# A change to a kernel

A Trainium2 kernel in Tile for eight cores. Each change is traced through the code before it is run; then its result is given, and at the end why.

## The inputs

From the reference program:

~~~python
kernel_name = 'mk_decoder_preln_d1_seqx_r4_88b04d'
~~~

The reference program's inputs, by name, type and shape, before any split over the cores:

~~~text
x: bfloat16 [4, 512, 256]
ctx_1024: bfloat16 [4, 1601, 256]
L0_attn_wq: bfloat16 [256, 256]
L0_attn_bq: bfloat16 [256]
L0_attn_wk: bfloat16 [256, 256]
L0_attn_bk: bfloat16 [256]
L0_attn_wv: bfloat16 [256, 256]
L0_attn_bv: bfloat16 [256]
L0_attn_wo: bfloat16 [256, 256]
L0_attn_bo: bfloat16 [256]
L0_attn_gamma: bfloat16 [256]
L0_attn_beta: bfloat16 [256]
L0_xattn_Wq: bfloat16 [256, 256]
L0_xattn_Wk: bfloat16 [256, 256]
L0_xattn_Wv: bfloat16 [256, 256]
L0_xattn_Wo: bfloat16 [256, 256]
L0_ffn_gate_w: bfloat16 [8, 256]
L0_ffn_w1: bfloat16 [8, 256, 256]
L0_ffn_b1: bfloat16 [8, 256]
L0_ffn_w2: bfloat16 [8, 256, 256]
L0_ffn_b2: bfloat16 [8, 256]
L0_ffn_w3: bfloat16 [8, 256, 256]
L0_ffn_b3: bfloat16 [8, 256]
L0_ffn_sw1: bfloat16 [512, 256]
L0_ffn_sw2: bfloat16 [512, 256]
L0_ffn_sw3: bfloat16 [256, 512]
~~~

## The kernel

This version passes the check below. Parts that the changes do not touch are left out, as marked.

~~~python
import numpy as np
import ml_dtypes
import concourse.bass as bass
from concourse import mybir
AF = mybir.ActivationFunctionType
ALU = mybir.AluOpType
AX = mybir.AxisListType
BF = mybir.dt.bfloat16
F32 = mybir.dt.float32
I32 = mybir.dt.int32
ET = mybir.EngineType
WARM = 8
FORCE = False
NK = 1601
NKT = 13
def input_shard_spec():
    return {
        "x": (("core_a", "core_b"), "hbm", None),
        "ctx_1024": (("core_a", "core_b"), None, None),
    }
def kernel(tc, ins, outs):
    nc = tc.nc
    mm = nc.tensor.matmul
    def const(name, arr):
        return nc.inline_tensor(np.ascontiguousarray(arr).astype(ml_dtypes.bfloat16), name=name)
# ... lines 26 to 34 left out
        sel_np[r, r, :] = 1.0
    c_sel = const("c_sel", sel_np)
    from contextlib import ExitStack
    with ExitStack() as es:
        es.enter_context(tc.manual_schedule(engines={ET.PE, ET.Activation, ET.DVE, ET.Pool}))
        cp = es.enter_context(tc.sbuf_pool(name="cp", bufs=1))
        wk = es.enter_context(tc.sbuf_pool(name="wk", bufs=2))
        pp = es.enter_context(tc.sbuf_pool(name="pp", bufs=6))
        psS = es.enter_context(tc.psum_pool(name="psS", bufs=2))
        psA = es.enter_context(tc.psum_pool(name="psA", bufs=1))
        psM = es.enter_context(tc.psum_pool(name="psM", bufs=3))
        def T(shape, dt, name):
            return cp.tile(shape, dt, name=name)
        x_sb = T([128, 2, 256], BF, "x_sb")
        xv = ins["x"][0].rearrange("(n p) d -> p n d", p=128)
        nc.sync.dma_start(out=x_sb[:, 0, :], in_=xv[:, 0, :])
        warm = T([128, 512], BF, "warm")
        nc.vector.memset(warm[:], 0.0)
        mhalf = T([128, 2], F32, "mhalf")
        nc.gpsimd.memset(mhalf[:], -0.5)
        cst_t = T([128, 272], BF, "cst")
        nc.scalar.dma_start(out=cst_t[:], in_=c_cst[:, :])
        ident = cst_t[:, 0:128]
        S4 = cst_t[0:4, 128:256]
        parm = cst_t[:, 256:264]
        wq = T([128, 2, 256], BF, "wq")
        wkk = T([128, 2, 256], BF, "wkk")
        wv = T([128, 2, 256], BF, "wv")
        bqx = T([128, 256], BF, "bqx")
        bkx = T([128, 256], BF, "bkx")
        bvr = T([4, 64], BF, "bvr")
        sel = T([128, 16, 128], BF, "sel")
        wo = T([64, 4, 256], BF, "wo")
        ones1 = T([128, 128], BF, "ones1")
        nc.gpsimd.memset(bkx[:], 0.0)
        nc.gpsimd.memset(bqx[:], 0.0)
        nc.vector.memset(ones1[:], 0.0)
        nc.vector.memset(ones1[0:1, :], 1.0)
        pad = {}
        for nm in ("k0", "q0", "k1", "q1"):
# ... lines 75 to 78 left out
        for t, nm in ((bkx, "L0_attn_bk"), (bqx, "L0_attn_bq")):
            nc.gpsimd.dma_start(out=t[0:1, :], in_=ins[nm][:].rearrange("(o d) -> o d", o=1))
        nc.scalar.dma_start(out=wv[:], in_=ins["L0_attn_wv"][:, :].rearrange("(k p) e -> p k e", p=128))
        nc.sync.dma_start(out=x_sb[:, 1, :], in_=xv[:, 1, :])
        nc.scalar.dma_start(out=bvr[:], in_=ins["L0_attn_bv"][:].rearrange("(j r) -> j r", j=4))
        nc.scalar.preload_act_table(AF.Exp)
        def tload(name, src, rows, cols):
            t = T([128, cols // 128, rows], BF, name)
            nc.sync.dma_start_transpose(out=t[:], in_=src)
            return t
        WT = {}
# ... lines 90 to 101 left out
        for t, nm in ((bo, "L0_attn_bo"), (gam, "L0_attn_gamma"), (bet, "L0_attn_beta")):
# ... lines 103 to 106 left out
        b2x = T([128, 256], BF, "b2x")
        b3 = T([128, 8, 256], BF, "b3")
        nc.sync.dma_start(out=gw[:], in_=ins["L0_ffn_gate_w"][:, :])
        nc.sync.dma_start(out=b1[:], in_=ins["L0_ffn_b1"][:, :].partition_broadcast(128))
        nc.sync.dma_start(out=b3[:], in_=ins["L0_ffn_b3"][:, :].partition_broadcast(128))
        sw1T = tload("sw1T", ins["L0_ffn_sw1"][:, :], 512, 256)
        sw2T = tload("sw2T", ins["L0_ffn_sw2"][:, :], 512, 256)
# ... lines 114 to 117 left out
        def busy(n, pool=None, tag="m"):
            pw = (pool or psM).tile([128, 512], F32, name=f"pw{n}", tag=tag)
            for _ in range(n):
                mm(pw[:], lhsT=warm[:, 0:128], rhs=warm[:], start=True, stop=True)
        busy(11)
        def drain(g):
            for _ in g:
                pass
        def fl2(ap):
            return ap.rearrange("p j t -> p (j t)")
        def fl3(ap):
            return ap.rearrange("p a j t -> p (a j t)")
        def ln_scale(stats_srcs, tag, own=""):
            n = len(stats_srcs)
            st = wk.tile([128, n, 6], F32, name="st" + tag, tag=f"st{n}{own}")
            mv = wk.tile([128, n, 2], F32, name="mv" + tag, tag=f"mv{n}{own}")
            for i, s in enumerate(stats_srcs):
                nc.vector.bn_stats(st[:, i, :], s)
            for i in range(n):
                nc.vector.bn_aggr(mv[:, i, :], st[:, i, :])
            ve = wk.tile([128, n], F32, name="ve" + tag, tag=f"ve{n}{own}")
            nc.vector.tensor_scalar(ve[:], mv[:, :, 1], 1e-5, None, ALU.add)
            rs = wk.tile([128, n], F32, name="rs" + tag, tag=f"rs{n}{own}")
            nc.gpsimd.tensor_tensor(rs[:], ve[:], mhalf[:, 0:n], ALU.pow)
            return mv, rs
        def layernorm(dst, src, tag):
            mv, rs = ln_scale([src], tag)
            nc.vector.tensor_scalar(dst, src, mv[:, 0, 0:1], rs[:, 0:1], ALU.subtract, ALU.mult)
        spare = [psM, "m"]
        def bank(shape, dt, name):
            return spare[0].tile(shape, dt, name=name, tag=spare[1])
        def transpose2(src_bf, name, tag="tr"):
            pt = bank([128, 2, 128], BF, "pt" + name)
            for k in range(2):
                nc.tensor.transpose(pt[:, k, :], src_bf[:, k * 128 : (k + 1) * 128], ident)
            o = wk.tile([128, 2, 128], BF, name="tr" + name, tag=tag)
            nc.vector.tensor_copy(o[:], pt[:])
            return o
        z1 = T([128, 2, 256], BF, "z1")
        zT = T([128, 2, 2, 128], BF, "zT")
        Qs = T([128, 2, 4, 4, 32], BF, "Qs")
        Ks = T([128, 2, 4, 4, 32], BF, "Ks")
# ... lines 160 to 162 left out
        KT = T([128, 2, NK], BF, "KT")
        nc.vector.memset(Qb[:, 0, :, :], 0.0)
        parmf = T([128, 8], F32, "parmf")
        def zself(t):
            mv, rs = ln_scale([x_sb[:, t, :]], f"a{t}")
            return lambda: nc.vector.tensor_scalar(z1[:, t, :], x_sb[:, t, :], mv[:, 0, 0:1], rs[:, 0:1], ALU.subtract, ALU.mult)
        def ztself(t):
            pt = psM.tile([128, 2, 128], BF, name=f"pz{t}", tag="m")
            for k in range(2):
                nc.tensor.transpose(pt[:, k, :], z1[:, t, k * 128 : (k + 1) * 128], ident)
            nc.vector.tensor_copy(zT[:, :, t, :], pt[:])
        def proj_self(t, nm, pool, tag, copy):
            w, bx = (wkk, bkx) if nm == "k" else (wq, bqx)
            pq = pool.tile([128, 4, 4, 16], F32, name=f"pq{nm}{t}", tag=tag)
            pqf = pq[:].rearrange("p j a d -> p (j a d)")
            for k in range(2):
                mm(pqf, lhsT=zT[:, k, t, :], rhs=w[:, k, :], start=(k == 0), stop=False)
            mm(pqf, lhsT=ones1[:], rhs=bx[:], start=False, stop=True)
            copy(pad[f"{nm}{t}"][:, :, :, 0:16], pq[:].rearrange("p j a d -> p a j d"))
        def turn_self(t, nm):
            dst = Ks if nm == "k" else Qs
            nc.vector.transpose(dst[:, t, :, :, :].rearrange("p a j t -> p (a j t)"), pad[f"{nm}{t}"][:].rearrange("p a j t -> p (a j t)"))
        def mask_self(t):
            for b in range(4):
                nc.vector.tensor_copy(Qb[32 * b : 32 * b + 32, t, b, :], fl3(Qs[32 * b : 32 * b + 32, t, :, :, :]))
        def vself(t):
            pv = psM.tile([128, 4, 4, 16], F32, name=f"pv{t}", tag="m")
            for g in range(4):
                for k in range(2):
                    for jj in range(4):
# ... lines 193 to 197 left out
                        )
            mm(pv[:].rearrange("p b a d -> p b (a d)"), lhsT=S4, rhs=bvr[:].unsqueeze(1).to_broadcast([4, 4, 64]),
               start=False, stop=True, skip_group_check=True)
            nc.vector.tensor_copy(Vs[:, 4 * t : 4 * t + 4, :, 0:16], pv[:])
        zself(0)()
        z1_late = zself(1)
        nc.gpsimd.memset(Vs[:, :, :, 16:17], 1.0)
        nc.gpsimd.tensor_copy(parmf[:], parm)
        nc.gpsimd.memset(Qb[:, 1, :, :], 0.0)
        nc.gpsimd.memset(Vx[:, :, :, 16:17], 1.0)
        nc.gpsimd.memset(sel[:], 0.0)
        nc.gpsimd.memset(b2[:], 0.0)
        nc.gpsimd.dma_start(out=sel[0:16, :, :], in_=c_sel[:, :, :])
        nc.gpsimd.dma_start(out=b2[0:8, :], in_=ins["L0_ffn_b2"][:, :])
        ztself(0)
        busy(2, psA, "acc")
        z1_late()
        proj_self(0, "k", psM, "m", nc.vector.tensor_copy)
        proj_self(0, "q", psM, "m", nc.scalar.copy)
        turn_self(0, "k")
        turn_self(0, "q")
        mask_self(0)
        busy(7, psA, "acc")
        done = {"k": 0, "v": 0}
        def kv_units():
            def kunit(c):
                n0, n1 = c * 512, min(NK, c * 512 + 512)
                if c == 3:
                    nc.gpsimd.tensor_copy(ctxT[:, :, 1600:1601], cT1[:, :, 15:16])
                for hb in range(2):
                    pk = psM.tile([128, 512], F32, name=f"pk{c}{hb}", tag="m")
# ... lines 229 to 236 left out
            def vunit(kt):
                n0, n1 = kt * 128, min(NK, kt * 128 + 128)
                pv2 = psM.tile([128, 256], F32, name=f"pvx{kt}", tag="m")
                for k in range(2):
                    mm(pv2[0 : n1 - n0, :], lhsT=ctxT[:, k, n0:n1], rhs=WT["Wv"][:, k, :],
                       start=(k == 0), stop=(k == 1))
                nc.vector.tensor_copy(
                    Vx[0 : n1 - n0, kt, :, 0:16],
                    pv2[0 : n1 - n0, :].rearrange("p (h d) -> p h d", d=16))
                done["v"] = n1
            for c in range(4):
                yield from kunit(c)
                for kt in range(4 * c, min(NKT, 4 * c + 4)):
                    vunit(kt)
                    yield 270
        cur = [None]
        def idle(n):
            while n > 0 and cur[0] is not None:
                a = cur[0].acc[:]
                a = a.rearrange("p b a d -> p (b a d)") if len(a.shape) == 4 else a.rearrange("p h d -> p (h d)")
                mm(a, lhsT=warm[:, 0:128], rhs=warm[:, 0:272], start=False, stop=False, skip_group_check=True)
                n -= 272
        good = T([128, 64], BF, "good")
        x1 = [T([128, 256], F32, f"x1_{t}") for t in range(2)]
        x2 = [T([128, 256], F32, f"x2_{t}") for t in range(2)]
        o_sb = T([128, 2, 256], BF, "o_sb")
        def softmax_out(acc, n, nm, gcol, shifted):
            den = wk.tile([128, n], F32, name="den" + nm, tag="den")
            nc.vector.tensor_copy(den[:], acc[:, :, 16])
            def count():
                lo = wk.tile([128, n], F32, name="lo" + nm, tag="lo")
                nc.vector.tensor_scalar(lo[:], den[:], 1e-30, None, ALU.is_ge)
                nc.vector.scalar_tensor_tensor(good[:, 16 * gcol : 16 * gcol + 16], den[:], 1e30, lo[:], ALU.is_le, ALU.mult)
            if gcol == 3 and not shifted:
                count()
            rec = wk.tile([128, n], F32, name="rec" + nm, tag="rec")
            nc.vector.reciprocal(rec[:], den[:])
            cx = wk.tile([128, 256], BF, name="cx" + nm, tag="cx")
            nc.vector.tensor_tensor(cx[:].rearrange("p (n d) -> p n d", d=16), acc[:, :, 0:16], rec[:].unsqueeze(2).to_broadcast([128, n, 16]), ALU.mult)
            return cx, (None if shifted or gcol == 3 else count)
        def neg_max_rows(mx, nm):
            nm_bf = wk.tile([128, 16], BF, name="nmx" + nm, tag="nmx")
            nc.vector.tensor_scalar(nm_bf[:], mx, -1.0, None, ALU.mult)
            pt = bank([16, 128], BF, "pnm" + nm)
            nc.tensor.transpose(pt[:], nm_bf[:], ident)
            r = wk.tile([16, 16, 128], BF, name="nmr" + nm, tag="nmr")
            nc.vector.tensor_tensor(r[:], sel[0:16, :, :], pt[:].unsqueeze(1).to_broadcast([16, 16, 128]), ALU.mult)
            return r
        class Self:
            def __init__(self, t, nm, shifted=False):
                self.t, self.nm, self.shifted = t, nm, shifted
            def steps(self):
                t, nm = self.t, self.nm
                self.acc = psA.tile([128, 4, 4, 17], F32, name="acc" + nm, tag="acc")
                out = []
                for a in range(4):
                    pair = {}
                    for bp in range(2):
                        out.append(self.step(a, bp, pair))
                return out
            def step(self, a, bp, pair):
                t, nm = self.t, self.nm
                def score():
                    ps = psS.tile([128, 2, 512], F32, name=f"ps{nm}{a}{bp}", tag="s")
                    for bb in range(2):
                        b = 2 * bp + bb
                        mm(ps[:, bb, :], lhsT=fl2(Ks[:, t, a, :, :]), rhs=Qb[:, t, b, :],
                           start=True, stop=True, skip_group_check=True)
                    P = pp.tile([128, 2, 512], BF, name=f"P{nm}{a}{bp}", tag="P")
                    nc.scalar.activation(P[:], ps[:], AF.Exp, scale=0.25)
                    pair[bp] = P
                def av():
                    P = pair[bp]
                    for bb in range(2):
                        b = 2 * bp + bb
                        for ap in range(4):
                            mm(self.acc[:, b, ap, :], lhsT=P[:, bb, 128 * ap : 128 * ap + 128], rhs=Vs[:, 4 * t + b, a, :],
                               start=(a == 0 and b == 0 and ap == 0), stop=(a == 3), skip_group_check=True)
                return score, av
            def post(self):
                t, nm = self.t, self.nm
                zb = wk.tile([128, 256], F32, name="zb" + nm, tag="zb")
                nc.gpsimd.tensor_tensor(zb[:], z1[:, t, :], bo[:], ALU.add)
                xb = wk.tile([128, 256], F32, name="xb" + nm, tag="xb")
                nc.gpsimd.tensor_tensor(xb[:], x_sb[:, t, :], bet[:], ALU.add)
                cx, count = softmax_out(self.acc[:].rearrange("p b a d -> p (b a) d"), 16, nm, t, self.shifted)
                yield
                cxv = cx[:].rearrange("p (b c) -> p b c", b=4)
                pt = bank([64, 4, 4, 32], BF, "ptc" + nm)
                for b in range(4):
                    nc.tensor.transpose(fl2(pt[:, b, :, :]), cxv[:, b, :], ident)
                cT = wk.tile([64, 4, 4, 32], BF, name="cT" + nm, tag="cT")
                nc.vector.tensor_copy(cT[:].rearrange("p j b t -> p b j t"), pt[:])
                if count:
                    count()
# ... lines 332 to 335 left out
                r = wk.tile([128, 256], F32, name="r" + nm, tag="r")
                nc.vector.tensor_tensor(r[:], po[:], zb[:], ALU.add)
                mv, rs = ln_scale([r[:]], "b" + nm)
                yield
                r2 = wk.tile([128, 256], F32, name="r2" + nm, tag="r2")
                nc.vector.scalar_tensor_tensor(r2[:], r[:], mv[:, 0, 0:1], gam[:], ALU.subtract, ALU.mult)
                nc.vector.scalar_tensor_tensor(x1[t][:], r2[:], rs[:, 0:1], xb[:], ALU.mult, ALU.add)
                mv, rs = ln_scale([x1[t][:]], "c" + nm)
                yield
                z2 = wk.tile([128, 256], BF, name="z2" + nm, tag="z2")
                nc.vector.tensor_scalar(z2[:], x1[t][:], mv[:, 0, 0:1], rs[:, 0:1], ALU.subtract, ALU.mult)
                yield
                yield
                yield
                if t == 0 and not self.shifted:
                    idle(1024)
                zt = transpose2(z2, "z2" + nm)
                yield
                if t == 0 and not self.shifted:
                    idle(512)
                pq = bank([128, 2, 128], F32, "pqx" + nm)
# ... lines 357 to 360 left out
                if t == 0:
                    pq2 = psM.tile([128, 128], F32, name="pqy" + nm, tag="m")
                    for k in range(2):
                        mm(pq2[:], lhsT=WT["Wq"][:, k, 0:128], rhs=zt[:, k, :], start=(k == 0), stop=(k == 1))
                self.Qm = [wk.tile([128, 4, 128], BF, name=f"Qm{nm}{v}", tag=f"Qm{v}") for v in range(4)]
                for v in (0, 1, 2, 3):
# ... lines 367 to 370 left out
                    u = v % 2
                    nc.vector.tensor_tensor(self.Qm[v][:], pq[:, v // 2, :].unsqueeze(1).to_broadcast([128, 4, 128]),
                                            parm[:, 4 * u : 4 * u + 4].unsqueeze(2).to_broadcast([128, 4, 128]), ALU.mult)
                yield
        ones = T([128, 1], BF, "ones")
        nc.gpsimd.memset(ones[:], 1.0)
        ones16 = T([16, 128], BF, "ones16")
        nc.gpsimd.memset(ones16[:], 1.0)
        fl = [T([1, 1], I32, f"fl{t}") for t in range(2)]
        def safe_flag(t):
            pgd = psM.tile([1, 2, 16], F32, name=f"pgd{t}", tag="m")
            mm(pgd[:], lhsT=ones[:], rhs=good[:].rearrange("p (c t n) -> p c t n", c=2, t=2)[:, :, t, :], start=True, stop=True)
            lo = wk.tile([1, 1], F32, name=f"gmin{t}", tag="gmin")
            nc.vector.tensor_reduce(lo[:], pgd[:].rearrange("p c n -> p (c n)"), AX.X, ALU.min)
            nc.vector.tensor_scalar(fl[t][:], lo[:], 127.5, None, ALU.is_lt if not FORCE else ALU.is_ge)
        class Cross:
            def __init__(self, t, nm, src, shifted=False):
                self.t, self.nm, self.src, self.shifted = t, nm, src, shifted
            def steps(self):
                self.acc = psA.tile([128, 16, 17], F32, name="accx" + self.nm, tag="acc")
                out = []
                for kt in range(NKT):
                    pair = {}
                    out += [self.step(kt, hb, pair) for hb in range(2)]
                return out
            def step(self, kt, hb, pair):
# ... lines 397 to 399 left out
                def score():
                    Qm = self.src.Qm
                    ps = psS.tile([128, 8, 128], F32, name=f"psx{nm}{kt}{hb}", tag="s")
                    for u in range(2):
                        mm(ps[0:nk, 4 * u : 4 * u + 4, :], lhsT=KT[:, hb, n0:n1], rhs=Qm[2 * hb + u][:],
                           start=True, stop=True, skip_group_check=True)
                    P = pp.tile([128, 8, 128], BF, name=f"Px{nm}{kt}{hb}", tag="P")
                    nc.scalar.activation(P[0:nk], ps[0:nk], AF.Exp, scale=0.25)
                    pair[hb] = P
                def av():
                    for i in range(8):
                        h = 8 * hb + i
                        mm(self.acc[:, h, :], lhsT=pair[hb][0:nk, i, :], rhs=Vx[0:nk, kt, h, :],
                           start=(kt == 0 and h == 0), stop=(kt == NKT - 1), skip_group_check=True)
                return score, av
            def post(self):
# ... lines 416 to 425 left out
                for k in range(2):
                    mm(po[:], lhsT=ct[:, k, :], rhs=WT["Wo"][:, k, :], start=(k == 0), stop=(k == 1))
                nc.vector.tensor_tensor(x2[t][:], po[:], x1[t][:], ALU.add)
        Qall = T([128, 16, 128], BF, "Qall")
        Pr = T([128, 512], BF, "Pr")
        mxr = T([128, 16], F32, "mxr")
        m4r = T([128, 16, 4], F32, "m4r")
        def loop(n):
            return tc.For_i(0, n, 1, hint_engines=())
        def redo(t):
            nm = f"r{t}"
            apool, atag = (psM, "m") if t == 0 else (psA, "acc")
            s_ = Self(t, "q" + nm, True)
            with loop(16) as i:
# ... lines 440 to 443 left out
            acc = apool.tile([128, 4, 4, 17], F32, name="acc" + nm, tag=atag)
            flat = acc[:].rearrange("p b a d -> p (b a d)")
            mm(flat, lhsT=warm[:, 0:128], rhs=warm[:, 0:272], start=True, stop=False, skip_group_check=True)
            with loop(4) as b:
                with loop(4) as a:
# ... lines 449 to 452 left out
                    for ap in range(4):
                        mm(acc[:, bass.ds(b, 1), ap, :].rearrange("p o d -> p (o d)"), lhsT=Pr[:, 128 * ap : 128 * ap + 128],
                           rhs=Vs[:, bass.ds(b + 4 * t, 1), bass.ds(a, 1), :].rearrange("p o r d -> p (o r d)"), start=False, stop=False, skip_group_check=True)
            mm(flat, lhsT=warm[:, 0:128], rhs=warm[:, 0:272], start=False, stop=True, skip_group_check=True)
            s_.acc = acc
            drain(s_.post())
            for v in range(4):
# ... lines 460 to 470 left out
            acx = apool.tile([128, 16, 17], F32, name="acx" + nm, tag=atag)
            flatx = acx[:].rearrange("p h d -> p (h d)")
            mm(flatx, lhsT=warm[:, 0:128], rhs=warm[:, 0:272], start=True, stop=False, skip_group_check=True)
            def block(v, kt, nk, nm2):
                ps = bank([128, 4, 128], F32, "pc" + nm2)
                psf = ps[0:nk, :, :].rearrange("p h q -> p (h q)")
                mm(psf, lhsT=KT[:, bass.ds(v // 2, 1), bass.ds(kt * 128, nk)].rearrange("p o k -> p (o k)"),
                   rhs=Qall[:, bass.ds(v * 4, 4), :].rearrange("p h q -> p (h q)"), start=True, stop=False)
                mm(psf, lhsT=ones16[:, 0:nk], rhs=nmx[:, bass.ds(v * 4, 4), :].rearrange("p h q -> p (h q)"), start=False, stop=True)
                nc.scalar.activation(Pr[0:nk, :], psf, AF.Exp, scale=0.25)
                for h in range(4):
                    mm(acx[:, bass.ds(v * 4 + h, 1), :].rearrange("p o d -> p (o d)"), lhsT=Pr[0:nk, 128 * h : 128 * h + 128],
                       rhs=Vx[0:nk, bass.ds(kt, 1), bass.ds(v * 4 + h, 1), :].rearrange("p o r d -> p (o r d)"), start=False, stop=False, skip_group_check=True)
# ... lines 484 to 487 left out
            mm(flatx, lhsT=warm[:, 0:128], rhs=warm[:, 0:272], start=False, stop=True, skip_group_check=True)
            c_.acc = acx
            drain(c_.post())
        def redo_if_unsafe(t):
            reg = nc.values_load(fl[t][0:1, 0:1], min_val=0, max_val=1, skip_runtime_bounds_check_because="it is the output of a comparison")
            if t == 1:
                spare[:] = [psS, "s"]
            with tc.If(reg != 0):
                redo(t)
            spare[:] = [psM, "m"]
        gT = T([128, 2, 8], BF, "gT")
        def emit_gate_t():
            nc.gpsimd.tensor_scalar(b2x[:], b2[:], 2.0, 0.0, ALU.mult, ALU.add)
            pg = psM.tile([128, 2, 8], BF, name="pg", tag="m")
            for k in range(2):
                nc.tensor.transpose(pg[:, k, :], gw[:, k * 128 : k * 128 + 128], cst_t[0:8, 0:8])
            nc.vector.tensor_copy(gT[:], pg[:])
        def gating(t, nm, tail):
            own = "t" if tail else ""
            z3 = wk.tile([128, 256], BF, name="z3" + nm, tag="z3" + own)
            mv, rs = ln_scale([x2[t][:]], "d" + nm, own)
            yield
            nc.vector.tensor_scalar(z3[:], x2[t][:], mv[:, 0, 0:1], rs[:, 0:1], ALU.subtract, ALU.mult)
            yield
            zt = transpose2(z3, "z3" + nm, tag="zt3" + own)
            yield
            pl = psM.tile([128, 8], F32, name="pl" + nm, tag="m")
            for k in range(2):
                mm(pl[:], lhsT=zt[:, k, :], rhs=gT[:, k, :], start=(k == 0), stop=(k == 1))
            lg = wk.tile([128, 8], F32, name="lg" + nm, tag="lg")
            nc.vector.tensor_copy(lg[:], pl[:])
            m8 = wk.tile([128, 8], F32, name="m8" + nm, tag="m8")
            nc.vector.max(m8[:], lg[:])
            ls = wk.tile([128, 8], F32, name="ls" + nm, tag="ls")
            nc.vector.tensor_scalar(ls[:], lg[:], m8[:, 0:1], None, ALU.subtract)
            msk = wk.tile([128, 8], F32, name="msk" + nm, tag="msk")
            nc.vector.tensor_scalar(msk[:], lg[:], m8[:, 1:2], None, ALU.is_ge)
            ex = wk.tile([128, 8], F32, name="ex" + nm, tag="ex")
            sm = wk.tile([128, 1], F32, name="sm" + nm, tag="sm")
            nc.scalar.activation(ex[:], ls[:], AF.Exp, accum_out=sm[:])
            return zt, msk, ex, sm
        def route(nm, msk, ex, sm):
            rsm = wk.tile([128, 1], F32, name="rsm" + nm, tag="rsm")
            nc.vector.reciprocal(rsm[:], sm[:])
            w8 = wk.tile([128, 8], F32, name="w8" + nm, tag="w8")
            nc.vector.scalar_tensor_tensor(w8[:], ex[:], rsm[:], msk[:], ALU.mult, ALU.mult)
            return w8
        def ffn_tail(t, nm):
            pipe = gating(t, nm, True)
            zt, msk, ex, sm = yield from pipe
            def proj(dst, w, c0):
                for k in range(2):
                    mm(dst, lhsT=zt[:, k, :], rhs=w[:, k, c0 : c0 + 512], start=(k == 0), stop=(k == 1))
            pgs, hs, hTs, x3s, prs = {}, {}, {}, {}, {}
            def lift(ep):
                pgs[ep] = psS.tile([128, 2, 512], F32, name=f"pg{nm}{ep}", tag="s")
                proj(pgs[ep][:, 0, :], w1T, 512 * ep)
                proj(pgs[ep][:, 1, :], w3T, 512 * ep)
            pu = psM.tile([128, 512], F32, name=f"pu{nm}0", tag="m")
            proj(pu[:], sw1T, 0)
            lift(0)
            yield
            pu2 = psM.tile([128, 512], F32, name=f"pu{nm}1", tag="m")
            proj(pu2[:], sw2T, 0)
            lift(1)
            sl = wk.tile([128, 512], BF, name="sl" + nm, tag="th")
            nc.scalar.activation(sl[:], pu[:], AF.Silu)
            w8 = route(nm, msk, ex, sm)
            us = {}
            def hu(ep):
                us[ep] = wk.tile([128, 2, 256], BF, name=f"u{nm}{ep}", tag="u")
                for e in range(2):
                    ee = 2 * ep + e
                    nc.vector.scalar_tensor_tensor(us[ep][:, e, :], pgs[ep][:, 0, 256 * e : 256 * e + 256], w8[:, ee : ee + 1], b1[:, ee, :], ALU.mult, ALU.add)
            def ha(ep):
                xt = wk.tile([128, 2, 256], BF, name=f"xt{nm}{ep}", tag="xt")
                hs[ep] = wk.tile([128, 4, 128], BF, name=f"hh{nm}{ep}", tag="hh")
                nc.scalar.activation(hs[ep][:].rearrange("p m h -> p (m h)"), us[ep][:].rearrange("p e h -> p (e h)"), AF.Silu)
                for e in range(2):
                    ee = 2 * ep + e
                    nc.scalar.mul(xt[:, e, :], pgs[ep][:, 1, 256 * e : 256 * e + 256], w8[:, ee : ee + 1])
                x3s[ep] = wk.tile([128, 2, 256], BF, name=f"x3{nm}{ep}", tag="x3")
                for e in range(2):
                    nc.gpsimd.tensor_tensor(x3s[ep][:, e, :], xt[:, e, :], b3[:, 2 * ep + e, :], ALU.add)
            hTb = psM.tile([128, 4, 128], BF, name="hTb" + nm, tag="m")
            yacc = psA.tile([128, 256], F32, name="y" + nm, tag="acc")
            p2s = [psM.tile([128, 2, 256], F32, name="p2a" + nm, tag="m"), psM.tile([128, 2, 256], F32, name="p2b" + nm, tag="m")]
            def flip(src, nm2, copy):
                for m in range(4):
                    nc.tensor.transpose(hTb[:, m, :], src[:, m, :], ident)
                o = wk.tile([128, 4, 128], BF, name="o" + nm2, tag="flip")
                copy(o[:], hTb[:])
                return o
            def down(ep):
                p2 = p2s[ep % 2]
                for e in range(2):
                    ee = 2 * ep + e
                    mm(p2[:, e, :], lhsT=sel[:, ee, :], rhs=b2[:], start=(e == 0), stop=False, skip_group_check=True)
                    for m in range(2):
                        mm(p2[:, e, :], lhsT=hTs[ep][:, 2 * e + m, :], rhs=w2T[:, m, 256 * ee : 256 * ee + 256], start=False, stop=(m == 1), skip_group_check=True)
                prs[ep] = wk.tile([128, 2, 256], BF, name=f"pr{nm}{ep}", tag="pr")
                for e in range(2):
                    nc.vector.scalar_tensor_tensor(prs[ep][:, e, :], p2[:, e, :], msk[:, 2 * ep + e : 2 * ep + e + 1], x3s[ep][:, e, :], ALU.mult, ALU.mult)
            def total(ep):
                for e in range(2):
                    mm(yacc[:], lhsT=ident, rhs=prs[ep][:, e, :], start=(ep == 0 and e == 0), stop=(ep == 3 and e == 1), skip_group_check=True)
            def turn(ep):
                hTs[ep] = flip(hs[ep], f"hT{nm}{ep}", nc.scalar.copy)
            hu(0)
            yield
            hu(1)
            ha(0)
            turn(0)
            g2 = wk.tile([128, 4, 128], BF, name="g2" + nm, tag="g2")
            nc.vector.tensor_tensor(g2[:].rearrange("p m t -> p (m t)"), pu2[:], sl[:], ALU.mult)
            ha(1)
            lift(2)
            hu(2)
            turn(1)
            ha(2)
            down(0)
            lift(3)
            hu(3)
            turn(2)
            ha(3)
            down(1)
            total(0)
            gt = flip(g2, f"gt{nm}", nc.vector.tensor_copy)
            down(2)
            for m in range(4):
                mm(yacc[:], lhsT=gt[:, m, :], rhs=sw3T[:, m, :], start=False, stop=False, skip_group_check=True)
            turn(3)
            total(1)
            down(3)
            total(2)
            total(3)
            nc.vector.tensor_tensor(o_sb[:, t, :], yacc[:], x2[t][:], ALU.add)
        def ffn(t, nm):
            zt, msk, ex, sm = yield from gating(t, nm, False)
            def proj(name, w, c0):
                pu = bank([128, 512], F32, name)
                for k in range(2):
                    mm(pu[:], lhsT=zt[:, k, :], rhs=w[:, k, c0 : c0 + 512], start=(k == 0), stop=(k == 1))
                    if k == 0:
                        yield 262
                return pu
            pu = yield from proj(f"pu{nm}0", sw1T, 0)
            yield -262
            mh = wk.tile([128, 8], F32, name="mh" + nm, tag="mh")
            nc.vector.tensor_scalar(mh[:], msk[:], 0.5, None, ALU.mult)
            b3m = wk.tile([128, 8, 256], BF, name="b3m" + nm, tag="b3m")
            for e in range(0, 8, 2):
                nc.gpsimd.tensor_tensor(b3m[:, e : e + 2, :], b3[:, e : e + 2, :], mh[:, e : e + 2].unsqueeze(2).to_broadcast([128, 2, 256]), ALU.mult)
            w8 = route(nm, msk, ex, sm)
            wh = wk.tile([128, 8], F32, name="wh" + nm, tag="wh")
            nc.vector.tensor_scalar(wh[:], w8[:], 0.5, None, ALU.mult)
            ths = wk.tile([128, 512], BF, name="ths" + nm, tag="th")
            nc.scalar.activation(ths[:], pu[:], AF.Tanh, scale=0.5)
            yield
            g1 = wk.tile([128, 512], BF, name="g1" + nm, tag="g1")
            nc.vector.scalar_tensor_tensor(g1[:], ths[:], 1.0, pu[:], ALU.add, ALU.mult)
            ysum = wk.tile([128, 2, 256], F32, name="ys" + nm, tag="ys")
            xz = wk.tile([128, 256], F32, name="xz" + nm, tag="xz")
            us, h2s, hTs, x3s, prs, p2s = {}, {}, {}, {}, {}, {}
            def up(ep):
                ph = yield from proj(f"ph{nm}{ep}", w1T, 512 * ep)
                u = wk.tile([128, 2, 256], BF, name=f"u{nm}{ep}", tag="u")
                for e in range(2):
                    nc.vector.scalar_tensor_tensor(u[:, e, :], ph[:, 256 * e : 256 * e + 256], w8[:, 2 * ep + e : 2 * ep + e + 1], b1[:, 2 * ep + e, :], ALU.mult, ALU.add)
                yield -262
                th = wk.tile([128, 512], BF, name=f"th{nm}{ep}", tag="th")
                uf = u[:].rearrange("p e h -> p (e h)")
                nc.scalar.activation(th[:], uf, AF.Tanh, scale=0.5)
                us[ep] = (th, uf)
            def act(ep):
                th, uf = us[ep]
                h2s[ep] = wk.tile([128, 2, 2, 128], BF, name=f"hh{nm}{ep}", tag="hh")
                nc.vector.scalar_tensor_tensor(h2s[ep][:].rearrange("p e m h -> p (e m h)"), th[:], 1.0, uf, ALU.add, ALU.mult)
            def gate(ep):
                p3 = yield from proj(f"p3{nm}{ep}", w3T, 512 * ep)
                x3s[ep] = wk.tile([128, 2, 256], BF, name=f"x3{nm}{ep}", tag="x3")
                for e in range(2):
                    ee = 2 * ep + e
                    nc.vector.scalar_tensor_tensor(x3s[ep][:, e, :], p3[:, 256 * e : 256 * e + 256], wh[:, ee : ee + 1], b3m[:, ee, :], ALU.mult, ALU.add)
                yield 262
            def flip(src, nm2, copy):
                pt = bank([128, 4, 128], BF, nm2)
                for m in range(4):
                    nc.tensor.transpose(pt[:, m, :], src[:, m, :], ident)
                o = wk.tile([128, 4, 128], BF, name="o" + nm2, tag="flip")
                copy(o[:], pt[:])
                return o
            def turn(ep):
                hTs[ep] = flip(h2s[ep][:].rearrange("p e m h -> p (e m) h"), f"hT{nm}{ep}", nc.vector.tensor_copy)
                yield 280
            def down_half(ep, e):
                if e == 0:
                    p2s[ep] = bank([128, 2, 256], F32, f"p2{nm}{ep}")
                ee = 2 * ep + e
                mm(p2s[ep][:, e, :], lhsT=sel[:, ee, :], rhs=b2x[:], start=(e == 0), stop=False, skip_group_check=True)
                for m in range(2):
                    mm(p2s[ep][:, e, :], lhsT=hTs[ep][:, 2 * e + m, :], rhs=w2T[:, m, 256 * ee : 256 * ee + 256], start=False, stop=(m == 1), skip_group_check=True)
            def product(ep):
                prs[ep] = wk.tile([128, 2, 256], BF, name=f"pr{nm}{ep}", tag="pr")
                nc.vector.tensor_tensor(prs[ep][:], p2s[ep][:], x3s[ep][:], ALU.mult)
            def down(ep):
                down_half(ep, 0)
                yield 393
                down_half(ep, 1)
                product(ep)
                yield 393
            def total(ep):
                if ep == 0:
                    nc.gpsimd.tensor_copy(ysum[:], prs[ep][:])
                else:
                    nc.gpsimd.tensor_tensor(ysum[:], ysum[:], prs[ep][:], ALU.add)
            yield from up(0)
            pu2 = yield from proj(f"pu{nm}1", sw2T, 0)
            act(0)
            g2 = wk.tile([128, 4, 128], BF, name="g2" + nm, tag="g2")
            nc.vector.scalar_tensor_tensor(g2[:].rearrange("p m t -> p (m t)"), pu2[:], 0.5, g1[:], ALU.mult, ALU.mult)
            yield 262
            yield from gate(0)
            yield from turn(0)
            gt = flip(g2, f"gt{nm}", nc.vector.tensor_copy)
            yield 280
            yield from up(1)
            yacc = psM.tile([128, 256], F32, name="y" + nm, tag="m")
            for m in range(4):
                mm(yacc[:], lhsT=gt[:, m, :], rhs=sw3T[:, m, :], start=(m == 0), stop=(m == 3))
            nc.vector.tensor_tensor(xz[:], yacc[:], x2[t][:], ALU.add)
            yield 524
            for ep in range(2):
                yield from down(ep)
                act(ep + 1)
                yield from gate(ep + 1)
                yield from turn(ep + 1)
                if ep == 0:
                    yield from up(2)
                total(ep)
            class Rest:
                down = staticmethod(down_half)
                def up():
                    ph = bank([128, 512], F32, f"ph{nm}3")
                    for k in range(2):
                        mm(ph[:], lhsT=zt[:, k, :], rhs=w1T[:, k, 1536:2048], start=(k == 0), stop=(k == 1))
                    u = wk.tile([128, 2, 256], BF, name=f"u{nm}3", tag="u")
                    us[3] = (ph, u)
                def bias(e):
                    ph, u = us[3]
                    nc.vector.scalar_tensor_tensor(u[:, e, :], ph[:, 256 * e : 256 * e + 256], w8[:, 6 + e : 7 + e], b1[:, 6 + e, :], ALU.mult, ALU.add)
                    if e == 1:
                        th = wk.tile([128, 512], BF, name=f"th{nm}3", tag="th")
                        uf = u[:].rearrange("p e h -> p (e h)")
                        nc.scalar.activation(th[:], uf, AF.Tanh, scale=0.5)
                        us[3] = (th, uf)
                def silu():
                    act(3)
                def product(ep):
                    product(ep)
                    if ep == 2:
                        total(2)
                        for e in range(2):
                            nc.gpsimd.tensor_tensor(xz[:], xz[:], ysum[:, e, :], ALU.add)
                def gate():
                    p3 = bank([128, 512], F32, f"p3{nm}3")
                    for k in range(2):
                        mm(p3[:], lhsT=zt[:, k, :], rhs=w3T[:, k, 1536:2048], start=(k == 0), stop=(k == 1))
                    xt = wk.tile([128, 2, 256], BF, name=f"xt{nm}3", tag="xt")
                    x3s[3] = wk.tile([128, 2, 256], BF, name=f"x3{nm}3", tag="x3")
                    for e in range(2):
                        nc.scalar.mul(xt[:, e, :], p3[:, 256 * e : 256 * e + 256], wh[:, 6 + e : 7 + e])
                    def bias():
                        nc.gpsimd.tensor_tensor(x3s[3][:], xt[:], b3m[:, 6:8, :], ALU.add)
                    return bias
                def turn():
                    hTs[3] = flip(h2s[3][:].rearrange("p e m h -> p (e m) h"), f"hT{nm}3", nc.scalar.copy)
                def finish():
                    nc.vector.tensor_tensor(xz[:], xz[:], prs[3][:, 0, :], ALU.add)
                    nc.vector.tensor_tensor(o_sb[:, t, :], xz[:], prs[3][:, 1, :], ALU.add)
            return Rest
        sa = [Self(t, f"s{t}") for t in range(2)]
# ... lines 770 to 773 left out
        def get_step(i):
            if 16 <= i < 42:
                n1 = min(NK, ((i - 16) // 2 + 1) * 128)
                while min(done["k"], done["v"]) < n1:
                    advance(bulk)
            if i in plan:
                steps.extend(plan[i].steps())
            return steps[i]
        def advance(lst):
            g = lst[0]
            try:
                return next(g) or 0
            except StopIteration:
                lst.pop(0)
                return None
        def first():
            ztself(1)
# ... lines 791 to 807 left out
        for i in range(total_steps):
# ... lines 809 to 834 left out
                def chain0():
                    yield from xa[0].post()
                    safe_flag(0)
                    for _ in range(3):
                        yield -100
                    redo_if_unsafe(0)
                    yield -100
                    left.append((yield from ffn(0, "f0")))
                chains.append(chain0())
            credit = min(credit + (0 if i < 2 else 200 if i < 16 else 250 if i < 42 else 440), 800)
            if i >= 18:
                while bulk and credit > 0:
                    credit -= advance(bulk) or 0
            if chains:
                c = advance(chains)
                credit -= (0 if i < 16 else 100) if not c else abs(c)
                if i >= 42:
                    while chains and c is not None and c > 0 and credit > 250:
                        c = advance(chains)
                        credit -= abs(c or 150)
            while bulk and credit > 0 and not 11 <= i < 15:
                credit -= advance(bulk) or 0
        cur[0] = None
        post = xa[1].post()
        next(post)
        while chains:
            drain(chains.pop(0))
        rest = left[0]
        rest.up()
        busy(4, psS, "s")
        rest.bias(0)
        next(post)
        rest.bias(1)
        drain(post)
        rest.down(2, 0)
        rest.down(2, 1)
        bias3 = rest.gate()
        busy(2, psS, "s")
        redo_if_unsafe(1)
        tail = ffn_tail(1, "f1")
        next(tail)
        bias3()
        rest.product(2)
        next(tail)
        rest.silu()
        next(tail)
        rest.turn()
        next(tail)
        rest.down(3, 0)
        rest.down(3, 1)
        next(tail)
        rest.product(3)
        rest.finish()
        ev = [T([128, 8, 256], BF, f"every{t}") for t in range(2)]
        ov = outs[0][:, :, :].rearrange("b s d -> (b s) d").rearrange("(r n p) d -> p r n d", p=128, n=2)
        with tc.collective(replica_groups=[list(range(8))], shared_outs=[ev[0][:], ev[1][:]], sems=2) as cc:
            r0, r1 = cc.sems
            cc.remote_dma_broadcast_einops(ev[0][:], o_sb[:, 0, :], remote_sem=r0, repeat="R p f -> S p R f")
            drain(tail)
            cc.remote_dma_broadcast_einops(ev[1][:], o_sb[:, 1, :], remote_sem=r1, repeat="R p f -> S p R f")
            cc.wait_inc(r0, 16, acquire=[ev[0][:]])
            nc.sync.dma_start(out=ov[:, :, 0, :], in_=ev[0][:])
            cc.wait_inc(r1, 16, acquire=[ev[1][:]])
        nc.sync.dma_start(out=ov[:, :, 1, :], in_=ev[1][:])
~~~

## The check

Each version is built for the chip and then run in the instruction-level simulator with its race detector on. The run must end, and the outputs must be finite and agree with the reference within bounds. A version can fail by a data race, a semaphore race, a deadlock, NaN or inf, wrong values, a read of memory that it has not written, or a refusal by the build. The simulator fills memory that was never written with NaN and refuses most reads of bytes that still belong to an earlier tile. Tile gives a tile its slot at its first write; tiles of one tag take their slots in the order in which the code first writes them, while other ready work may be reordered; a deadlock over slots is found when the kernel is built.

## Change 1, to the kernel above

~~~diff
--- before.py
+++ after.py
@@ -50,8 +50,6 @@
         nc.sync.dma_start(out=x_sb[:, 0, :], in_=xv[:, 0, :])
         warm = T([128, 512], BF, "warm")
         nc.vector.memset(warm[:], 0.0)
-        mhalf = T([128, 2], F32, "mhalf")
-        nc.gpsimd.memset(mhalf[:], -0.5)
         cst_t = T([128, 272], BF, "cst")
         nc.scalar.dma_start(out=cst_t[:], in_=c_cst[:, :])
         ident = cst_t[:, 0:128]
@@ -135,10 +133,8 @@
                 nc.vector.bn_stats(st[:, i, :], s)
             for i in range(n):
                 nc.vector.bn_aggr(mv[:, i, :], st[:, i, :])
-            ve = wk.tile([128, n], F32, name="ve" + tag, tag=f"ve{n}{own}")
-            nc.vector.tensor_scalar(ve[:], mv[:, :, 1], 1e-5, None, ALU.add)
             rs = wk.tile([128, n], F32, name="rs" + tag, tag=f"rs{n}{own}")
-            nc.gpsimd.tensor_tensor(rs[:], ve[:], mhalf[:, 0:n], ALU.pow)
+            nc.gpsimd.tensor_scalar(rs[:], mv[:, :, 1], 1e-5, -0.5, ALU.add, ALU.pow)
             return mv, rs
         def layernorm(dst, src, tag):
             mv, rs = ln_scale([src], tag)
@@ -261,18 +257,19 @@
         x2 = [T([128, 256], F32, f"x2_{t}") for t in range(2)]
         o_sb = T([128, 2, 256], BF, "o_sb")
         def softmax_out(acc, n, nm, gcol, shifted):
+            rec = wk.tile([128, n], F32, name="rec" + nm, tag="rec")
+            nc.vector.reciprocal(rec[:], acc[:, :, 16])
+            cx = wk.tile([128, 256], BF, name="cx" + nm, tag="cx")
+            nc.vector.tensor_tensor(cx[:].rearrange("p (n d) -> p n d", d=16), acc[:, :, 0:16], rec[:].unsqueeze(2).to_broadcast([128, n, 16]), ALU.mult)
             den = wk.tile([128, n], F32, name="den" + nm, tag="den")
-            nc.vector.tensor_copy(den[:], acc[:, :, 16])
+            if not shifted:
+                nc.vector.tensor_copy(den[:], acc[:, :, 16])
             def count():
                 lo = wk.tile([128, n], F32, name="lo" + nm, tag="lo")
                 nc.vector.tensor_scalar(lo[:], den[:], 1e-30, None, ALU.is_ge)
                 nc.vector.scalar_tensor_tensor(good[:, 16 * gcol : 16 * gcol + 16], den[:], 1e30, lo[:], ALU.is_le, ALU.mult)
             if gcol == 3 and not shifted:
                 count()
-            rec = wk.tile([128, n], F32, name="rec" + nm, tag="rec")
-            nc.vector.reciprocal(rec[:], den[:])
-            cx = wk.tile([128, 256], BF, name="cx" + nm, tag="cx")
-            nc.vector.tensor_tensor(cx[:].rearrange("p (n d) -> p n d", d=16), acc[:, :, 0:16], rec[:].unsqueeze(2).to_broadcast([128, n, 16]), ALU.mult)
             return cx, (None if shifted or gcol == 3 else count)
         def neg_max_rows(mx, nm):
             nm_bf = wk.tile([128, 16], BF, name="nmx" + nm, tag="nmx")
@@ -546,7 +543,6 @@
             pu = psM.tile([128, 512], F32, name=f"pu{nm}0", tag="m")
             proj(pu[:], sw1T, 0)
             lift(0)
-            yield
             pu2 = psM.tile([128, 512], F32, name=f"pu{nm}1", tag="m")
             proj(pu2[:], sw2T, 0)
             lift(1)
@@ -559,24 +555,25 @@
                 for e in range(2):
                     ee = 2 * ep + e
                     nc.vector.scalar_tensor_tensor(us[ep][:, e, :], pgs[ep][:, 0, 256 * e : 256 * e + 256], w8[:, ee : ee + 1], b1[:, ee, :], ALU.mult, ALU.add)
-            def ha(ep):
-                xt = wk.tile([128, 2, 256], BF, name=f"xt{nm}{ep}", tag="xt")
+            def hs_(ep):
                 hs[ep] = wk.tile([128, 4, 128], BF, name=f"hh{nm}{ep}", tag="hh")
                 nc.scalar.activation(hs[ep][:].rearrange("p m h -> p (m h)"), us[ep][:].rearrange("p e h -> p (e h)"), AF.Silu)
+            def xt_(ep):
+                xt = wk.tile([128, 2, 256], BF, name=f"xt{nm}{ep}", tag="xt")
+                x3s[ep] = wk.tile([128, 2, 256], BF, name=f"x3{nm}{ep}", tag="x3")
                 for e in range(2):
                     ee = 2 * ep + e
                     nc.scalar.mul(xt[:, e, :], pgs[ep][:, 1, 256 * e : 256 * e + 256], w8[:, ee : ee + 1])
-                x3s[ep] = wk.tile([128, 2, 256], BF, name=f"x3{nm}{ep}", tag="x3")
-                for e in range(2):
-                    nc.gpsimd.tensor_tensor(x3s[ep][:, e, :], xt[:, e, :], b3[:, 2 * ep + e, :], ALU.add)
+                    nc.gpsimd.tensor_tensor(x3s[ep][:, e, :], xt[:, e, :], b3[:, ee, :], ALU.add)
             hTb = psM.tile([128, 4, 128], BF, name="hTb" + nm, tag="m")
             yacc = psA.tile([128, 256], F32, name="y" + nm, tag="acc")
             p2s = [psM.tile([128, 2, 256], F32, name="p2a" + nm, tag="m"), psM.tile([128, 2, 256], F32, name="p2b" + nm, tag="m")]
-            def flip(src, nm2, copy):
+            def flip(src, nm2, copy, pt=None):
+                pt = pt or hTb
                 for m in range(4):
-                    nc.tensor.transpose(hTb[:, m, :], src[:, m, :], ident)
+                    nc.tensor.transpose(pt[:, m, :], src[:, m, :], ident)
                 o = wk.tile([128, 4, 128], BF, name="o" + nm2, tag="flip")
-                copy(o[:], hTb[:])
+                copy(o[:], pt[:])
                 return o
             def down(ep):
                 p2 = p2s[ep % 2]
@@ -591,32 +588,36 @@
             def total(ep):
                 for e in range(2):
                     mm(yacc[:], lhsT=ident, rhs=prs[ep][:, e, :], start=(ep == 0 and e == 0), stop=(ep == 3 and e == 1), skip_group_check=True)
-            def turn(ep):
-                hTs[ep] = flip(hs[ep], f"hT{nm}{ep}", nc.scalar.copy)
+            def turn(ep, pt=None):
+                hTs[ep] = flip(hs[ep], f"hT{nm}{ep}", nc.scalar.copy, pt)
             hu(0)
-            yield
+            hs_(0)
+            xt_(0)
             hu(1)
-            ha(0)
+            yield
             turn(0)
+            hs_(1)
             g2 = wk.tile([128, 4, 128], BF, name="g2" + nm, tag="g2")
             nc.vector.tensor_tensor(g2[:].rearrange("p m t -> p (m t)"), pu2[:], sl[:], ALU.mult)
-            ha(1)
+            xt_(1)
             lift(2)
             hu(2)
             turn(1)
-            ha(2)
             down(0)
+            hs_(2)
             lift(3)
+            xt_(2)
             hu(3)
             turn(2)
-            ha(3)
+            xt_(3)
             down(1)
+            hs_(3)
             total(0)
             gt = flip(g2, f"gt{nm}", nc.vector.tensor_copy)
+            turn(3, psS.tile([128, 4, 128], BF, name="hTc" + nm, tag="s"))
             down(2)
             for m in range(4):
                 mm(yacc[:], lhsT=gt[:, m, :], rhs=sw3T[:, m, :], start=False, stop=False, skip_group_check=True)
-            turn(3)
             total(1)
             down(3)
             total(2)
@@ -882,7 +883,6 @@
         next(tail)
         rest.down(3, 0)
         rest.down(3, 1)
-        next(tail)
         rest.product(3)
         rest.finish()
         ev = [T([128, 8, 256], BF, f"every{t}") for t in range(2)]
~~~

### Trace

1. The hunks in order.
 - The `mhalf` tile and its Pool memset are removed.
 - `ln_scale` loses `ve`. `rs` now comes from one Pool `tensor_scalar` on `mv[:, :, 1]` with (add 1e-5, pow -0.5).
 - `softmax_out`: `rec` reads PSUM `acc[:, :, 16]` directly. The copy into `den` moves after `cx` and is skipped if `shifted`.
 - `ffn_tail`: one `yield` is dropped after `lift(0)`, and the second one moves behind `hu(1)`.
 - `ha` is split into `hs_` (tags "u", "hh") and `xt_` (tags "xt", "x3", bank 1 of `pgs`).
 - `flip` and `turn` take an optional `pt`.
 - The drained body is reordered. `turn(3)` moves ahead of `down(2)` and writes a new psS "s" tile `hTc`.
 - The driver loses one `next(tail)`.

2. `mhalf` and `ve`. The only printed use of `mhalf` was the removed `ALU.pow` line, and `ve` lived only in `ln_scale`. The new operation computes (var + 1e-5)^-0.5, as the old pair did. Its input `mv` is an SBUF fp32 tile written by `bn_aggr` on DVE, and `rs` is SBUF too, so Pool touches no PSUM. Two-op Pool `tensor_scalar` already appears in `emit_gate_t`, and Pool pow appeared in the old line. The Trainium skill does not say whether Pool takes pow in this form. The `[128, n]` view with step 2 matches `rs[:]` in shape. Reader and writer of `mv` are on two engines, and Tile orders them from the tracked access. Shape, memory and formula agree; a small legality doubt stays.

3. `softmax_out`. Does `reciprocal` read a legal operand? `acc` is fp32 in PSUM and the read is by DVE, which the PSUM page of the Trainium skill allows; the output is SBUF. `cx` has one PSUM input and `rec` in SBUF, as before. For `shifted == False`, `den` is written before either path of `count()` reads it: the immediate call for `gcol == 3` stands after the copy, and the returned closure runs later still. For `shifted == True`, `den` is never written, but the return is `None` and the immediate call is guarded by `not shifted`, so nothing reads it. An untouched tile takes no slot, since a slot comes at the first write. The values are unchanged.

4. Yield count. Old yields in the tail: three in `gating`, one after `lift(0)`, one after `hu(0)`, against five `next(tail)` calls. New yields: three plus one after `hu(1)`, against four calls (before `bias3`, after `rest.product(2)`, after `rest.silu`, after `rest.turn`). `drain(tail)` then takes the rest. No `StopIteration` can arise from the count.

5. psM tag "m", 3 slots. From `rest.turn` on, first writes are: `ptz3`, `hTf03`, `pl`, `pu`, `pu2`, `p2f03` (now after `pu2`), `hTb`, `p2a`, `p2b`. Can `p2f03` starve? `pu` is freed by `sl` and `pl` by `lg`, both in the fourth `next`. `pu2` lives until `g2`, in the drain. So at most `pu`, `pu2` and `p2f03` are live, which is three.
 `hTb` in `turn(0)` takes the slot of `pu`, or of `p2f03` after `rest.product(3)`. `p2a` comes in `down(0)`, after `g2` frees `pu2`. At `down(1)` the live set is `hTb`, `p2a`, `p2b`, again three. Strict rotation gives the same answer: `hTb` after `pu`, `p2a` after `pu2`, `p2b` after `p2f03`.

6. psS tag "s", 2 slots. `lift(0)` and `lift(1)` fill both. `lift(2)` needs `pgs[0]` read by `hu(0)` and `xt_(0)`; both ran before the yield. `lift(3)` needs `hu(1)` and `xt_(1)`, and `xt_(1)` stands just before `lift(2)`. `hTc` needs `pgs[2]`, read by `hu(2)` and `xt_(2)`; both precede `turn(2)`. Its 1 KiB per partition fits the 4 KiB slot. All releases stand earlier in the code.
 Python's `pt or hTb` picks `hTc` if a tile object is truthy. Were it falsy, `hTb` would be used, which is dependency-tracked as well.

7. Tag "flip", 2 bufs, is the riskiest. The order is `hTf03`, `hTs[0]`, `hTs[1]`, `hTs[2]`, `gt`, `hTs[3]`. `hTs[1]` needs `rest.down(3, ...)`, which comes before the drain. `hTs[2]` in `turn(2)` needs `down(0)` past, and it is. `gt` needs `down(1)` past, and it is.
 `hTs[3]` is now asked for while `hTs[2]` (read by `down(2)`) and `gt` (read by the `sw3T` loop) are both still needed later in the code. Is that a cycle? The blocked instruction is the ACT copy. On PE the `hTc` transposes come first and wait only for `hs_(3)`, which stands ahead of the copy on ACT. PE then reaches `down(2)`, which needs `hTs[2]` (already copied), `p2a` (read by the DVE product of `down(0)`), `sel`, `b2` and `w2T`. None wait for the blocked copy. When `down(2)` has read `hTs[2]`, the slot frees and the copy runs; `down(3)` comes after. ACT has no later tail work to hold back. No cycle forms.
 The old body had the same shape of wait: `x3s[2]` was written by `ha(2)` before `down(0)` had read `x3s[0]`.

8. Tag "x3", 2 bufs. `x3s[0]` is now first written before `rest.product(3)`. Live then are f0's `x3s[3]` and the new `x3s[0]`; f0's `x3s[2]` was read by `rest.product(2)`. `x3s[1]` in `xt_(1)` follows `rest.product(3)`, and `x3s[2]` follows `down(0)`. `x3s[3]` in `xt_(3)` stands before `down(1)`, which reads `x3s[1]`. Pool waits there on the DVE product of `down(1)`; that product needs PE `down(1)` and `x3s[1]`, both independent of the blocked Pool add. The ACT muls write "xt", not "x3", so ACT goes on.

9. Tags "u", "hh", "xt", "pr".
 - "u": `us[2]` needs `hs_(0)`, `us[3]` needs `hs_(1)`; both stand earlier.
 - "hh": `hs[0]` and `hs[1]` follow `rest.turn`, which read f0's last tile. `hs[2]` needs `turn(0)` and `hs[3]` needs `turn(1)`, both past.
 - "xt": f0's tile was consumed by `bias3()`. Each later tile waits only for an earlier Pool add.
 - "pr": `prs[0]` follows `rest.finish`. `prs[2]` needs `total(0)` and `prs[3]` needs `total(1)`, both earlier.

10. Data order inside the tail. `hs_(ep)` follows `hu(ep)` for every ep: 0 before the yield, 1 after `turn(0)`, 2 after `down(0)`, 3 after `down(1)`. `turn(ep)` follows `hs_(ep)`. `down(ep)` follows `turn(ep)` and `xt_(ep)`: `xt_(0)` at the yield, `xt_(1)` before `down(1)`, `xt_(2)` and `xt_(3)` before `down(2)` and `down(3)`. `w8` comes from `route` before `hu(0)`. `sl` and `pu2` both exist before `g2`.

11. `yacc` accumulation. `total(0)` with e 0 still issues first with `start=True`. The four `sw3T` matmuls, `total(1)`, `total(2)` and `total(3)` follow, and the last carries `stop`. Of these matmuls only the flagged first clears bits over its bank, by the PSUM page of the Trainium skill, and `yacc` owns its bank. In `down`, e 0 clears the bank of `p2` and e 1 overwrites where bits are clear, as before. `hTc` is read by ACT only after its transposes, through a tracked dependency.

12. Weighing. Every early first write finds a slot that a non-blocked engine releases. All values keep their formulas, and no read precedes its write. The riskiest new access is the ACT copy into `hTs[3]` while `hTs[2]` and `gt` hold both "flip" slots; it closes by `down(2)` on PE, which does not depend on that copy. Remaining doubt lies in Pool's add/pow `tensor_scalar` and in how the builder treats the blocked copy. The forecast is a pass.

Verdict before the run: it passes the check (chance of passing: 85 in 100).

### Result

The version was refused by the build.

~~~text
AssertionError: tensor_scalar on nc.gpsimd: op0=add and op1=pow must each be one of bypass, add, subtract, mult, max, min, is_equal, is_gt, is_ge, is_le, is_lt, the Pool engine's TENSOR_SCALAR op set (neuron-cc: NCC_IXCG966 "Instruction engine check failed (Pool)"; a bit-vector op pair is a Vector-engine-only form there, NCC_IBIR766). not_equal and the bit-vector ops run on nc.vector.tensor_scalar; divide, pow, mod and abs_max on neither engine's tensor_scalar
~~~

## Trying a fix

The message refuses a `tensor_scalar` on `nc.gpsimd` whose pair is `op0=add`, `op1=pow`; only `pow` is missing from the Pool list it prints. The one printed call with that pair is the new `rs` line in `ln_scale`. Its first call is `zself(0)()`, so the build stops before the rewritten `ffn_tail` is reached. Step 2 left a legality doubt here, but took the old `ALU.pow` line as support: that line was a `tensor_tensor`, a different instruction. The message also denies `pow` to the Vector `tensor_scalar`, so moving engines cures nothing. A repair can supply the power by the accepted `tensor_tensor`, which needs `mhalf` back, and the epsilon by listed operations. Both can stay on Pool without `ve`, which keeps the aim of taking work off Vector. `emit_gate_t`, the other printed Pool `tensor_scalar`, uses mult and add and is legal.

~~~diff
--- before.py
+++ after.py
@@ -51,4 +51,6 @@
         warm = T([128, 512], BF, "warm")
         nc.vector.memset(warm[:], 0.0)
+        mhalf = T([128, 2], F32, "mhalf")
+        nc.gpsimd.memset(mhalf[:], -0.5)
         cst_t = T([128, 272], BF, "cst")
         nc.scalar.dma_start(out=cst_t[:], in_=c_cst[:, :])
@@ -135,5 +137,6 @@
                 nc.vector.bn_aggr(mv[:, i, :], st[:, i, :])
             rs = wk.tile([128, n], F32, name="rs" + tag, tag=f"rs{n}{own}")
-            nc.gpsimd.tensor_scalar(rs[:], mv[:, :, 1], 1e-5, -0.5, ALU.add, ALU.pow)
+            nc.gpsimd.tensor_scalar(rs[:], mv[:, :, 1], 1.0, 1e-5, ALU.mult, ALU.add)
+            nc.gpsimd.tensor_tensor(rs[:], rs[:], mhalf[:, 0:n], ALU.pow)
             return mv, rs
         def layernorm(dst, src, tag):
~~~

Mult by 1.0 and add of 1e-5 are both in the printed list, and the `tensor_tensor` power passed before. It rewrites `rs` in place, as `total` does with `ysum`, on the same partitions, with Tile ordering the two. `mhalf` holds 8 bytes of data per partition, which the first kernel also held. The main risk is a slot deadlock in the reordered tail that this refusal hid; the "flip", "x3" and "m" chains each appear to end in an unblocked reader. Chance of passing: 85 in 100.

The patched version passed the check.

The run confirms that the refusal is gone and that the Pool mult and add, followed by the in-place `tensor_tensor` power, agree with the reference; it was not run on a chip. The patch cures the fault. It gives up the removal of `mhalf` and the one-instruction form, but keeps `ve` and its Vector add out. No other printed Pool `tensor_scalar` needs mending. The reordered tail passed only together with the rest, so none of its hunks is proven alone.

## Why change 1 failed

The case turns on a rule that the message gives: an op is legal or not for one instruction on one engine, and the power belongs to no `tensor_scalar`. Before the change the exponent came in as a tensor, through the `tensor_tensor` form that the builder takes, so the lines never met that rule. No shape, slot or order of events matters to it.

On a chip. The build refuses this version, so no program exists and nothing reaches a chip.

The trace in hindsight. Step 2 went wrong. It looked at the right line and named the doubt, but shrank it to "a small legality doubt" on two precedents. The one in `emit_gate_t` uses mult and add but no pow, and the old power line is another instruction. The two were added together as if legality went by engine and op alone.

The printed code gave a hint: the old lines keep a whole constant tile `mhalf` of -0.5 and a separate `ve`, work that a fused scalar pow would have made needless. That is a sign, not proof; the op list itself is only in the message.

Step 12 kept "Remaining doubt lies in Pool's add/pow `tensor_scalar`" yet the trace ranked the "flip" slots as riskier. The reordered tail also stands in the patched version, which passed, so it hid no second fault that the check reports. Step 5 has one slip without effect on the result: it lists `ptz3` among the first writes from `rest.turn` on, but those transposes run in the third `next(tail)`, after `rest.silu()` and before `rest.turn()`.

To carry over. When a change moves an op into another instruction, on the same engine or another, check the op against the op set of that instruction on that engine: pow in a Pool `tensor_tensor` says nothing of pow in a `tensor_scalar`. A constant tile kept only to feed such an op is a hint that the scalar form is refused.
